# A change to a kernel

A Trainium2 kernel in Tile for eight cores. Each change is traced through the code before it is run; then its result is given, and at the end why.

## The inputs

From the reference program:

~~~python
kernel_name = 'mk_prb_d1_jaxref_r4_38bd3c'
_drawn_inputs = setup_float32
def setup_float32(seed: int=0):
    np.random.seed(seed)
    _w = jnp.asarray
    def _L0_attn_setup():
        import jax, jax.numpy as jnp
        import numpy as np
        K_FACTOR = 0.5
        key = jax.random.key(0)
        k1, k2, k3, k4 = jax.random.split(key, 4)
        B, S, H, I = (1, 512, 1024, 2752)
        x = jax.random.normal(k1, (B, S, H), dtype=jnp.float32)
        w_gate = jax.random.normal(k2, (I, H), dtype=jnp.float32) * 0.02
        w_up = jax.random.normal(k3, (I, H), dtype=jnp.float32) * 0.02
        w_down = jax.random.normal(k4, (H, I), dtype=jnp.float32) * 0.02
        return {'x': x, 'w_gate': w_gate, 'w_up': w_up, 'w_down': w_down}
    _L0_attn_in = _L0_attn_setup()
    def _L0_ffn_setup():
        import jax, jax.numpy as jnp
        import numpy as np
        HID, INT, LAT, NE, K = (1024, 2048, 512, 8, 2)
        LN_EPS = 1e-05
        def _layernorm(x, gamma, beta):
            mu = jnp.mean(x, axis=-1, keepdims=True)
            var = jnp.var(x, axis=-1, keepdims=True)
            return (x - mu) * jax.lax.rsqrt(var + LN_EPS) * gamma + beta
        key = jax.random.key(0)
        ks = jax.random.split(key, 8)
        s = lambda d: 1.0 / np.sqrt(d)
        return {'hidden_states': jax.random.normal(ks[0], (4, 512, HID), jnp.float32), 'gate_w': jax.random.normal(ks[1], (HID, NE), jnp.float32) * s(HID), 'up_w': jax.random.normal(ks[2], (HID, INT), jnp.float32) * s(HID), 'down_w': jax.random.normal(ks[3], (INT, HID), jnp.float32) * s(INT), 'fc1_w': jax.random.normal(ks[4], (HID, LAT), jnp.float32) * s(HID), 'fc2_w': jax.random.normal(ks[5], (LAT, HID), jnp.float32) * s(LAT), 'expert_w': jax.random.normal(ks[6], (LAT, LAT), jnp.float32), 'ln_gamma': jnp.ones((HID,), jnp.float32), 'ln_beta': jnp.zeros((HID,), jnp.float32)}
    _L0_ffn_in = _L0_ffn_setup()
    _d = {'L0_attn_x': _L0_attn_in['x'], 'L0_attn_w_gate': _L0_attn_in['w_gate'], 'L0_attn_w_up': _L0_attn_in['w_up'], 'L0_attn_w_down': _L0_attn_in['w_down'], 'L0_ffn_gate_w': _L0_ffn_in['gate_w'], 'L0_ffn_up_w': _L0_ffn_in['up_w'], 'L0_ffn_down_w': _L0_ffn_in['down_w'], 'L0_ffn_fc1_w': _L0_ffn_in['fc1_w'], 'L0_ffn_fc2_w': _L0_ffn_in['fc2_w'], 'L0_ffn_expert_w': _L0_ffn_in['expert_w'], 'L0_ffn_ln_gamma': _L0_ffn_in['ln_gamma'], 'L0_ffn_ln_beta': _L0_ffn_in['ln_beta']}
    _x0 = _d['L0_attn_x']
    _d['L0_attn_x'] = jax.random.normal(jax.random.fold_in(jax.random.key(0), 1), (4, 512, 1024), dtype=_x0.dtype)
    del _x0
    return _d
def setup_float32(seed=0):
    import zlib
    import numpy as np
    out = dict(_drawn_inputs(seed))
    spreads = {'L0_ffn_ln_gamma': (1.0, 0.2), 'L0_ffn_ln_beta': (0.0, 0.1)}
    factors = {}
    for name, (base, spread) in spreads.items():
        noise = np.random.default_rng([zlib.crc32(name.encode()), seed]).standard_normal(out[name].shape)
        drawn = base * np.exp(spread * noise) if base else spread * noise
        out[name] = jnp.asarray(drawn.astype(out[name].dtype))
    for name, factor in factors.items():
        out[name] = (out[name] * factor).astype(out[name].dtype)
    return out
def setup_inputs():
    return {k: jnp.asarray(v).astype(jnp.bfloat16) for k, v in setup_float32(0).items()}
~~~

## The kernel

This version passes the check below.

~~~python
from concourse import mybir
import concourse.bass as bass
from concourse.libnrt import PhysicalAddress, get_dma_mask_from_physical, logical_to_physical_core_id
AF = mybir.ActivationFunctionType
ALU = mybir.AluOpType
BF = mybir.dt.bfloat16
F32 = mybir.dt.float32
I16 = mybir.dt.int16
KB = 1024
I_DIM = 2752
NCH = 22
KEEP0 = 1376
FIRST, SECOND = 1, 0
PARTS = (
    (FIRST, 0, 512),
    (FIRST, 512, 512),
    (SECOND, 0, 256),
    (SECOND, 256, 256),
    (SECOND, 512, 256),
    (SECOND, 768, 128),
)
HALVES = (slice(0, 64), slice(64, 128))
ALL = slice(0, 128)
STORES = (
    (FIRST, 0, 256, ALL),
    (FIRST, 256, 256, ALL),
    (FIRST, 512, 512, ALL),
    (SECOND, 0, 256, ALL),
    (SECOND, 256, 256, ALL),
    (SECOND, 512, 256, ALL),
    (SECOND, 768, 256, HALVES[0]),
    (SECOND, 768, 256, HALVES[1]),
)
NCHUNKS = [(0, 256), (256, 256), (512, 512), (1024, 512), (1536, 512), (2048, 512), (2560, 192)]
GP = [(0, 256), (256, 256), (512, 512), (1024, 512), (1536, 512), (2048, 512), (2560, 192)]
DP = [(0, 8), (8, 15), (15, 22)]
UP = [(2560, 192), (0, 256), (256, 512), (768, 512), (1280, 512), (1792, 512), (2304, 256)]
NWARM = 18
GROUPS = [list(range(8))]
def input_shard_spec():
    a8 = ("core_a", "core_b", "hbm")
    return {
        "L0_attn_x": (("core_a", "core_b"), "hbm", None),
        "L0_attn_w_gate": (None, a8),
        "L0_attn_w_up": (None, a8),
        "L0_attn_w_down": (a8, None),
        "L0_ffn_fc1_w": (a8, None),
    }
def kernel(tc, ins, outs):
    nc = tc.nc
    x_d = ins["L0_attn_x"][0, :, :].rearrange("(t p) h -> p t h", p=128)
    with tc.sbuf_pool(name="arena", bufs=1) as ar, tc.sbuf_pool(name="small", bufs=1) as sm, tc.psum_pool(
        name="mm", bufs=8
    ) as pm, tc.manual_schedule():
        gT = ar.tile([128, 8, I_DIM + 8], BF, name="gT", offset=0)
        dT = ar.tile([128, 8, NCH, 128], BF, name="dT", offset=0)
        uT = ar.tile([128, 8, I_DIM], BF, name="uT", offset=44 * KB)
        fin = ar.tile([128, 2, 8, 1024], BF, name="fin", offset=44 * KB)
        y = ar.tile([128, 2, 1024], F32, name="y", offset=76 * KB)
        upw = ar.tile([128, 8, 2048], BF, name="upw", offset=88 * KB)
        dnw = [ar.tile([128, 4, 1024], BF, name="dnw%d" % i, offset=(88 + 8 * i) * KB) for i in range(4)]
        fold = ar.tile([128, 8, 512], BF, name="fold", offset=56 * KB)
        fold_r = ar.tile([128, 512], BF, name="fold_r", offset=64 * KB)
        fc2 = ar.tile([128, 4, 1024], BF, name="fc2", offset=48 * KB)
        sfd = ar.tile([128, 2 * NCH + 7, 128], BF, name="sfd", offset=128 * KB)
        SO = (0, NCH + 1)
        sT = [sfd[:, o : o + NCH, :] for o in SO]
        f_T = sfd[:, 2 * NCH + 1 : 2 * NCH + 5, :]
        S0 = 128 * KB + 256 * (2 * NCH + 7)
        W5 = 5632
        AB = 2 * I_DIM
        s_s = ar.tile([128, NCH * 128 + 128], BF, name="s0", offset=S0)
        s_f = ar.tile([128, NCH * 128 + 768], BF, name="s1", offset=S0 + W5 + 256)
        s_t = [s_s, s_f]
        u_x = [s_s[:, 2816:2944], s_f[:, 3456:3584]]
        rl = ar.tile([128, 2, 512], BF, name="rl", offset=S0 + W5 + 256)
        S0 += 256 + 1536
        ab = [ar.tile([128, I_DIM], BF, name="ab%d" % t, offset=S0 + 2 * W5 + t * AB) for t in range(2)]
        pT = ar.tile([128, NCH, 256], BF, name="pT", offset=S0 + 2 * W5 + 2 * AB)
        junk = [ar.tile([128, I_DIM], BF, name="junk%d" % t, offset=S0 + 4 * W5 + (2 + t) * AB) for t in range(2)]
        gam = ar.tile([128, 1024], BF, name="gam", offset=124 * KB)
        bet = ar.tile([128, 1024], BF, name="bet", offset=126 * KB)
        rows = ar.tile([128, 2, 1024], BF, name="rows", offset=84 * KB)
        g_T = ar.tile([128, I_DIM], BF, name="g_T", offset=S0 + 4 * W5 + 3 * AB)
        u_T = ar.tile([128, I_DIM], BF, name="u_T", offset=S0 + 4 * W5 + 4 * AB)
        d_T = ar.tile([128, NCH, 128], BF, name="d_T", offset=S0 + 4 * W5 + 4 * AB)
        R0 = S0 + 5 * W5 + 4 * AB
        xT = ar.tile([128, 8, 256], BF, name="xT", offset=R0)
        hT = ar.tile([128, 16, 256], BF, name="hT", offset=R0 + 4 * KB)
        exw = ar.tile([128, 4, 512], BF, name="exw", offset=116 * KB)
        eo = ar.tile([128, 4, 256], BF, name="eo", offset=84 * KB)
        x1 = ar.tile([128, 2, 1024], BF, name="x1", offset=120 * KB)
        xj = ar.tile([128, 4, 512], BF, name="xj", offset=S0 + 2 * W5)
        xr = ar.tile([128, 8, 258], BF, name="xr", offset=S0 + 2 * W5 + AB)
        P0 = S0 + 2 * W5 + 2 * AB
        muB = ar.tile([128, 256], F32, name="muB", offset=P0)
        dhi = ar.tile([128, 2, 128], BF, name="dhi", offset=P0 + KB)
        dlo = ar.tile([128, 2, 128], BF, name="dlo", offset=P0 + KB + 512)
        z = [ar.tile([128, 256], F32, name="z%d" % b, offset=P0 + (2 + b) * KB) for b in range(2)]
        idn = sm.tile([128, 128], BF, name="idn")
        ones = sm.tile([128, 128], BF, name="ones")
        G0 = S0 + 4 * W5 + 2 * AB
        diag = ar.tile([128, 128], BF, name="diag", offset=G0)
        thrB = [ar.tile([128, 128], BF, name="thrB%d" % t, offset=G0 + 256 * (t + 1)) for t in range(2)]
        mhalf = sm.tile([128, 1], F32, name="mhalf")
        st = sm.tile([128, 2, 2, 6], F32, name="st")
        mv = sm.tile([128, 2, 2], F32, name="mv")
        rstd = sm.tile([128, 2], F32, name="rstd")
        mean = sm.tile([128, 2, 2], F32, name="mean")
        mu = sm.tile([128, 2], F32, name="mu")
        ncs = sm.tile([128, 4], F32, name="ncs")
        rs = sm.tile([128, 2], F32, name="rs")
        rs2 = sm.tile([128, 2], F32, name="rs2")
        lg = sm.tile([128, 2, 8], F32, name="lg")
        t8 = sm.tile([128, 2, 8], F32, name="t8")
        rw = sm.tile([128, 2], F32, name="rw")
        cand = sm.tile([128, 1], F32, name="cand")
        cnt = sm.tile([128, 1], F32, name="cnt")
        okb = sm.tile([128, 1], F32, name="okb")
        nb = sm.tile([128, 1], F32, name="nb")
        asum = sm.tile([128, 1], F32, name="asum")
        q = sm.tile([128, 1], F32, name="q")
        scr = sm.tile([128, 16], BF, name="scr")
        thr = [sm.tile([128, 1], I16, name="thr%d" % t) for t in range(2)]
        def after(first, load):
            tc.add_manual_dep(
                load.ins,
                first.ins.name,
                mybir.DependencyInfo(mybir.DependencyClass.Sync, mybir.DependencyReason.DATA),
                reason="behind the exchange",
            )
        upw_d = ins["L0_ffn_up_w"][:, :].rearrange("(c p) f -> p c f", p=128)
        def upw_load(lo, n, c=0, cn=8):
            return nc.sync.dma_start(out=upw[:, c : c + cn, lo : lo + n], in_=upw_d[:, c : c + cn, lo : lo + n])
        for t in range(2):
            for h in range(2):
                nc.sync.dma_start(out=x1[:, t, 512 * h : 512 * h + 512], in_=x_d[:, t, 512 * h : 512 * h + 512])
        for c in range(0, 8, 2):
            upw_load(0, 256, c, 2)
        upw_load(256, 256, 0, 4)
        upw_load(256, 256, 4, 4)
        for i, n in enumerate(("L0_ffn_ln_gamma", "L0_ffn_ln_beta")):
            nc.sync.dma_start(out=rows[0:1, i, :], in_=ins[n][None, :])
        upw_load(512, 256, 0, 4)
        upw_load(512, 256, 4, 4)
        upw_load(768, 256)
        upw_load(1024, 256)
        upw_load(1280, 256, 0, 4)
        nc.sync.dma_start_transpose(out=g_T[:, None, :], in_=ins["L0_attn_w_gate"][:, :])
        upw_load(1280, 256, 4, 4)
        upw_load(1536, 256, 0, 4)
        upw_load(1536, 256, 4, 4)
        upw_load(1792, 256, 0, 4)
        def mm_tile():
            return pm.tile([128, 512], F32, name="mmp")
        def tr_tile():
            return pm.tile([128, 8, 128], BF, name="mmp")
        nc.gpsimd.memset(ones[:], 1.0)
        nc.gpsimd.memset(idn[:], 0.0)
        nc.gpsimd.affine_select(
            out=idn[:], in_=idn[:], pattern=[[-1, 128]], compare_op=ALU.not_equal, fill=1.0, base=0, channel_multiplier=1
        )
        nc.gpsimd.memset(mhalf[:], -0.5)
        nc.vector.memset(xr[:, :, 256:257], -1.0)
        nc.vector.memset(cand[:], 16384.0)
        nc.vector.memset(nb[:], 0.5 - 16384.0)
        def bn(src, t, c):
            nc.vector.bn_stats(out=st[:, t, c, :], in_=src[:, t, 512 * c : 512 * c + 512])
        def ln_scale(t, dst):
            r = dst[:, t : t + 1]
            nc.vector.bn_aggr(out=mv[:, t, :], in_=st[:, t, :, :])
            nc.gpsimd.tensor_scalar(out=r, in0=mv[:, t, 1:2], scalar1=1e-5, scalar2=None, op0=ALU.add)
            nc.gpsimd.tensor_tensor(out=r, in0=r, in1=mhalf[:], op=ALU.pow)
        def ln_norm(dst, src, t, lo=0, hi=1024, op1=ALU.mult):
            nc.vector.tensor_scalar(
                out=dst[:, t, lo:hi],
                in0=src[:, t, lo:hi],
                scalar1=mv[:, t, 0:1],
                scalar2=rstd[:, t : t + 1],
                op0=ALU.subtract,
                op1=op1,
            )
        warm = mm_tile()
        for i in range(NWARM):
            nc.tensor.matmul(warm[:, 0:128], lhsT=ones[:], rhs=ones[:], start=(i == 0), stop=(i == NWARM - 1))
        def x_sum(t, h):
            sl = slice(512 * h, 512 * h + 512)
            nc.vector.tensor_scalar(
                out=xj[:, 2 * t + h, :],
                in0=x1[:, t, sl],
                scalar1=1.0 / 1024,
                scalar2=None,
                op0=ALU.mult,
                op1=ALU.add,
                accum_out=mean[:, t, h : h + 1],
            )
        def x_transpose(t, c, n):
            tp = tr_tile()
            for k in range(n):
                h = 128 * (c + k)
                nc.tensor.transpose(tp[:, k, :], x1[:, t, h : h + 128], idn[:])
            return tp
        tps = {}
        for t, h in ((0, 0), (0, 1), (1, 0)):
            x_sum(t, h)
        for t, c, n in ((0, 0, 4), (0, 4, 4), (1, 0, 2), (1, 2, 2), (1, 4, 4)):
            tps[t, c] = x_transpose(t, c, n)
        for t, c, n in ((0, 0, 4), (1, 0, 2), (1, 2, 2), (0, 4, 4), (1, 4, 4)):
            ev = nc.vector.tensor_copy if (t, c) == (1, 0) else nc.scalar.copy
            ev(out=xr[:, c : c + n, 128 * t : 128 * t + 128], in_=tps[t, c][:, 0:n, :])
        x_sum(1, 1)
        nc.vector.tensor_tensor(out=mu[:], in0=mean[:, :, 0], in1=mean[:, :, 1], op=ALU.add)
        for t in range(2):
            nc.vector.tensor_scalar(
                out=dhi[:, t, :], in0=idn[:], scalar1=mu[:, t : t + 1], scalar2=None, op0=ALU.mult
            )
        for t in range(2):
            nc.vector.scalar_tensor_tensor(
                out=dlo[:, t, :], in0=idn[:], scalar=mu[:, t : t + 1], in1=dhi[:, t, :], op0=ALU.mult, op1=ALU.subtract
            )
        def x_var(t):
            bn(x1, t, 0)
            bn(x1, t, 1)
            ln_scale(t, rs)
        x_var(0)
        def raw_mm(ps, i, cs):
            for c in cs:
                nc.tensor.matmul(
                    ps[:, 0:257],
                    lhsT=upw[:, c, 128 * i : 128 * i + 128],
                    rhs=xr[:, c, 0:257],
                    start=(c == 0),
                    stop=(c == 7),
                )
        early = [mm_tile() for i in range(4)]
        for c in (0, 2):
            for i in range(2):
                raw_mm(early[i], i, range(c, c + 2))
        ps = mm_tile()
        for t in range(2):
            for k, d in enumerate((dhi, dlo)):
                nc.tensor.matmul(
                    ps[:, 128 * t : 128 * t + 128], lhsT=ones[:], rhs=d[:, t, :], start=(k == 0), stop=(k == 1)
                )
        nc.scalar.copy(out=muB[:], in_=ps[:, 0:256])
        for c in (4, 6):
            for i in range(2):
                raw_mm(early[i], i, range(c, c + 2))
        for cs in (range(4), range(4, 8)):
            for i in range(2, 4):
                raw_mm(early[i], i, cs)
        for c in range(0, 8, 2):
            nc.vector.tensor_tensor(
                out=xT[:, c : c + 2, :],
                in0=xr[:, c : c + 2, 0:256],
                in1=muB[:, None, :].to_broadcast([128, 2, 256]),
                op=ALU.subtract,
            )
        x_var(1)
        nc.gpsimd.tensor_tensor(out=rs2[:], in0=rs[:], in1=rs[:], op=ALU.mult)
        for i, ps in enumerate(early):
            nc.scalar.copy(out=ncs[:, i : i + 1], in_=ps[:, 256:257])
            nc.vector.scalar_tensor_tensor(
                out=z[i % 2][:], in0=muB[:], scalar=ncs[:, i : i + 1], in1=ps[:, 0:256], op0=ALU.mult, op1=ALU.add
            )
            nc.vector.scalar_tensor_tensor(
                out=hT[:, i, :], in0=z[i % 2][:], scalar=0.0, in1=z[i % 2][:], op0=ALU.max, op1=ALU.mult
            )
        def gcast(cc, k, dst, src, o, n):
            inc = cc.remote_dma_broadcast_einops(
                dst[:, :, o : o + n], src[:, o : o + n], remote_sem=cc.sems[k], repeat="R p f -> S p R f"
            )
            cc.wait_inc(cc.sems[k], inc, acquire=[dst[:, :, o : o + n]])
        with tc.collective(replica_groups=GROUPS, shared_outs=[gT[:, :, 0:I_DIM]], sems=len(GP)) as cc:
            for i, (o, n) in enumerate(GP):
                gcast(cc, i, gT, g_T, o, n)
        nc.gpsimd.partition_broadcast(gam[:], rows[0:1, 0, :])
        nc.gpsimd.partition_broadcast(bet[:], rows[0:1, 1, :])
        g_in = nc.gpsimd.tensor_copy(out=scr[:, 0:11], in_=gT[:, 0, 0:I_DIM:256])
        def up_mm(ps, j, b, lo, n, cs=range(8), at=None):
            at = 256 * b if at is None else at
            i = 2 * j + b
            for c in cs:
                m = nc.tensor.matmul(
                    ps[:, at + lo : at + lo + n],
                    lhsT=upw[:, c, 128 * i : 128 * i + 128],
                    rhs=xT[:, c, lo : lo + n],
                    start=(c == 0),
                    stop=(c == 7),
                )
            return m
        def up_out(ps, j):
            a = nc.scalar.activation(out=rl[:, j % 2, :], in_=ps[:], func=AF.Relu)
            nc.vector.tensor_tensor(
                out=hT[:, 2 * j : 2 * j + 2, :].rearrange("p a b -> p (a b)"), in0=ps[:], in1=rl[:, j % 2, :], op=ALU.mult
            )
            return a
        def up_split(j):
            split = [mm_tile() for b in range(2)]
            for cs in (range(4), range(4, 8)):
                for b in range(2):
                    m = up_mm(split[b], j, b, 0, 256, cs, 0)
                if (j, cs[0]) == (5, 0):
                    after(m, upw_load(1792, 256, 4, 4))
            for b, ps in enumerate(split):
                r = rl[:, j % 2, 256 * b : 256 * b + 256]
                nc.scalar.activation(out=r, in_=ps[:, 0:256], func=AF.Relu)
                nc.vector.tensor_tensor(out=hT[:, 2 * j + b, :], in0=ps[:, 0:256], in1=r, op=ALU.mult)
        up_split(2)
        for j in range(3, 5):
            ps = mm_tile()
            for b in range(2):
                up_mm(ps, j, b, 0, 256)
            up_out(ps, j)
        for j in range(5, 8):
            up_split(j)
        def proj(t, w, o, n):
            ps = mm_tile()
            for c in range(8):
                nc.tensor.matmul(
                    ps[:, 0:n],
                    lhsT=xT[:, c, 128 * t : 128 * t + 128],
                    rhs=w[:, c, o : o + n],
                    start=(c == 0),
                    stop=(c == 7),
                )
            return ps
        def gate(t, k):
            o, n = NCHUNKS[k]
            ps = proj(t, gT, o, n if n > 192 else 200)
            if n == 192:
                nc.vector.tensor_copy(out=lg[:, t, :], in_=ps[:, 192:200])
            for lo, m, at in ((0, n, o),) if n > 192 else ((0, 192, o), (128, 64, o + 192)):
                a = nc.scalar.activation(out=s_t[t][:, at : at + m], in_=ps[:, lo : lo + m], func=AF.Silu, scale=rs[:, t : t + 1])
            nc.vector.tensor_scalar(
                out=ab[t][:, o : o + n].bitcast(I16),
                in0=s_t[t][:, o : o + n].bitcast(I16),
                scalar1=0x7FFF,
                scalar2=None,
                op0=ALU.bitwise_and,
            )
            return a
        def d_search(t):
            bit = 16384
            while bit >= 1:
                nc.vector.tensor_scalar(
                    out=junk[0][:].bitcast(I16),
                    in0=ab[t][:].bitcast(I16),
                    scalar1=cand[:],
                    scalar2=None,
                    op0=ALU.is_lt,
                    op1=ALU.add,
                    accum_out=cnt[:],
                )
                nc.vector.tensor_scalar(
                    out=okb[:], in0=cnt[:], scalar1=float(KEEP0), scalar2=float(bit), op0=ALU.is_le, op1=ALU.mult
                )
                last = bit == 1
                nc.vector.scalar_tensor_tensor(
                    out=thr[t][:] if last else cand[:],
                    in0=okb[:],
                    scalar=-1.0 if last else -bit / 2.0,
                    in1=cand[:],
                    op0=ALU.add,
                    op1=ALU.add,
                )
                bit //= 2
                yield
        def a_search(t):
            bit = 16384
            while bit >= 1:
                nc.scalar.activation(
                    out=junk[1][:], in_=ab[t][:].bitcast(I16), func=AF.Sign, bias=nb[:], scale=1.0, accum_out=asum[:]
                )
                nc.scalar.activation(out=q[:], in_=asum[:], func=AF.Sign, bias=1.0, scale=1.0)
                if bit > 1:
                    nc.scalar.activation(out=nb[:], in_=q[:], func=AF.Identity, bias=nb[:], scale=-bit / 2.0)
                bit //= 2
                yield
        ds, as_ = d_search(FIRST), a_search(SECOND)
        def dstep(n=1):
            for _ in range(n):
                next(ds, None)
        def astep(n=1):
            for _ in range(n):
                next(as_, None)
        for k in range(3):
            sent = gate(SECOND, k)
            gate(FIRST, k)
        after(
            sent,
            nc.sync.dma_start(
                out=gT[:, :, I_DIM : I_DIM + 8], in_=ins["L0_ffn_gate_w"][:, :].rearrange("(c p) f -> p c f", p=128)
            ),
        )
        nc.sync.dma_start(out=s_f[:, 2816:3328], in_=ins["L0_ffn_fc1_w"][:, :])
        for at in (3328, 3392):
            nc.sync.dma_start(out=s_f[:, at : at + 64], in_=ins["L0_attn_w_down"][:, 2688:2752])
        for k in range(3, 7):
            gate(SECOND, k)
        astep()
        gate(FIRST, 3)
        astep()
        gate(FIRST, 4)
        gate(FIRST, 5)
        gate(FIRST, 6)
        def after_u(load):
            after(u_in, load)
        dnw_d = ins["L0_ffn_down_w"][:, :].rearrange("(c p) f -> p c f", p=128)
        def dnw_load(i, lo=0, hi=4):
            return nc.sync.dma_start(out=dnw[i][:, lo:hi, :], in_=dnw_d[:, 4 * i + lo : 4 * i + hi, :])
        after(sent, dnw_load(0, 0, 2))
        after(g_in, nc.sync.dma_start_transpose(out=u_T[:, None, :], in_=ins["L0_attn_w_up"][:, :]))
        dnw_load(0, 2, 4)
        with tc.collective(replica_groups=GROUPS, shared_outs=[uT[:]], sems=len(UP)) as cc:
            for i, (o, n) in enumerate(UP):
                gcast(cc, i, uT, u_T, o, n)
        u_in = nc.gpsimd.tensor_copy(out=scr[:, 0:6], in_=uT[:, 0, 200:I_DIM:500])
        def u_rows(ps, i, at):
            for c in range(8):
                nc.tensor.matmul(
                    ps[:, at : at + 256],
                    lhsT=uT[:, c, 128 * i : 128 * i + 128],
                    rhs=xT[:, c, :],
                    start=(c == 0),
                    stop=(c == 7),
                )
        for jj in range(-1, 10):
            ps = mm_tile()
            if jj < 0:
                for t in range(2):
                    for c in range(8):
                        nc.tensor.matmul(
                            ps[:, 256 + 64 * t : 320 + 64 * t],
                            lhsT=xT[:, c, 128 * t : 128 * t + 128],
                            rhs=uT[:, c, 2688:2752],
                            start=(c == 0),
                            stop=(c == 7),
                        )
                u_rows(ps, 20, 0)
                for t in range(2):
                    for at in (0, 64):
                        nc.scalar.copy(out=u_x[t][:, at : at + 64], in_=ps[:, 256 + 64 * t : 320 + 64 * t])
                ev = nc.scalar.copy(out=pT[:, 20, :], in_=ps[:, 0:256])
                exw_d = ins["L0_ffn_expert_w"][:, :].rearrange("(c p) f -> p c f", p=128)
                after(ev, nc.sync.dma_start(out=exw[:], in_=exw_d))
            else:
                u_rows(ps, 2 * jj, 0)
                u_rows(ps, 2 * jj + 1, 256)
                ev = nc.scalar.copy(out=pT[:, 2 * jj : 2 * jj + 2, :].rearrange("p a b -> p (a b)"), in_=ps[:])
                if jj == 2:
                    after(ev, dnw_load(1, 0, 2))
                    dnw_load(1, 2, 4)
                    after_u(nc.sync.dma_start_transpose(out=sfd[:, NCH + 1 :, :], in_=s_f[:]))
                    after_u(nc.sync.dma_start_transpose(out=d_T[:, 0:21, :], in_=ins["L0_attn_w_down"][:, 0:2688]))
                    after_u(nc.sync.dma_start_transpose(out=sfd[:, 0 : NCH + 1, :], in_=s_s[:]))
                    nc.gpsimd.tensor_copy(out=d_T[:, 21, :], in_=sfd[:, 2 * NCH + 5, :])
                    for t, c in ((FIRST, 2 * NCH + 6), (SECOND, NCH)):
                        nc.gpsimd.tensor_copy(out=pT[:, 21, 128 * t : 128 * t + 128], in_=sfd[:, c, :])
                    dnw_load(2, 0, 2)
                    dnw_load(2, 2, 4)
            if jj % 2:
                astep()
        ps = mm_tile()
        for k in range(4):
            nc.tensor.matmul(ps[:], lhsT=f_T[:, k, :], rhs=exw[:, k, :], start=(k == 0), stop=(k == 3))
        fold_out = nc.scalar.copy(out=fold_r[:], in_=ps[:])
        with tc.collective(replica_groups=GROUPS, shared_outs=[dT[:], fold[:]], sems=len(DP) + 1) as cc:
            inc = cc.remote_dma_broadcast_einops(
                fold[:], fold_r[:], remote_sem=cc.sems[len(DP)], repeat="R p f -> S p R f"
            )
            cc.wait_inc(cc.sems[len(DP)], inc, acquire=[fold[:]])
            def latent(src, w, dst, kk, j):
                ps = mm_tile()
                for b in range(2):
                    m = 2 * j + b
                    for c in range(kk):
                        nc.tensor.matmul(
                            ps[:, 256 * b : 256 * b + 256],
                            lhsT=w[:, c, 128 * m : 128 * m + 128],
                            rhs=src[:, c, :],
                            start=(c == 0),
                            stop=(c == kk - 1),
                        )
                nc.vector.tensor_copy(out=dst[:, 2 * j : 2 * j + 2, :].rearrange("p a b -> p (a b)"), in_=ps[:])
            astep()
            dstep(15)
            def on_diag(t):
                nc.vector.tensor_tensor(
                    out=diag[:], in0=idn[:], in1=thr[t][:].bitcast(BF).to_broadcast([128, 128]), op=ALU.mult
                )
            on_diag(FIRST)
            for t in range(2):
                nc.vector.max(out=t8[:, t, :], in_=lg[:, t, :])
                nc.vector.tensor_scalar(
                    out=rw[:, t : t + 1],
                    in0=t8[:, t, 0:1],
                    scalar1=t8[:, t, 1:2],
                    scalar2=rs2[:, t : t + 1],
                    op0=ALU.add,
                    op1=ALU.mult,
                )
            def ffn_down(pss, t, c0, c1):
                for c in range(c0, c1):
                    for hh in range(2):
                        m = nc.tensor.matmul(
                            pss[hh][:],
                            lhsT=hT[:, c, 128 * t : 128 * t + 128],
                            rhs=dnw[c // 4][:, c % 4, 512 * hh : 512 * hh + 512],
                            start=(c == 0),
                            stop=(c == 15),
                        )
                return m
            def shared_out(pss, t):
                for hh in range(2):
                    o = y[:, t, 512 * hh : 512 * hh + 512]
                    r = rs2[:, t : t + 1]
                    if t == FIRST:
                        nc.scalar.activation(out=o, in_=pss[hh][:], func=AF.Identity, scale=r)
                    else:
                        nc.vector.tensor_scalar(out=o, in0=pss[hh][:], scalar1=r, scalar2=None, op0=ALU.mult)
            def routed(t):
                for hh in range(2):
                    ps = mm_tile()
                    for c in range(4):
                        nc.tensor.matmul(
                            ps[:],
                            lhsT=eo[:, c, 128 * t : 128 * t + 128],
                            rhs=fc2[:, c, 512 * hh : 512 * hh + 512],
                            start=(c == 0),
                            stop=(c == 3),
                        )
                    sl = slice(512 * hh, 512 * hh + 512)
                    nc.vector.scalar_tensor_tensor(
                        out=y[:, t, sl], in0=ps[:], scalar=rw[:, t : t + 1], in1=y[:, t, sl], op0=ALU.mult, op1=ALU.add
                    )
            def signed(t):
                nc.vector.tensor_tensor(
                    out=pT[:, :, 128 * t : 128 * t + 128],
                    in0=pT[:, :, 128 * t : 128 * t + 128],
                    in1=sT[t],
                    op=ALU.mult,
                )
                sb = sT[t].bitcast(I16)
                nc.vector.tensor_scalar(out=sb, in0=sb, scalar1=0x7FFF, scalar2=None, op0=ALU.bitwise_and)
            def spread(t):
                ps = mm_tile()
                nc.tensor.matmul(ps[:, 0:128], lhsT=ones[:], rhs=diag[:], start=True, stop=True)
                return ps
            def mask(t, ps):
                nc.vector.tensor_copy(out=thrB[t][:], in_=ps[:, 0:128])
                for lo, hi in ((0, 6), (6, 14), (14, 22)) if t == FIRST else ((14, 22), (0, 6), (6, 14)):
                    if lo != 0:
                        yield
                    m = sT[t][:, lo:hi, :]
                    p = pT[:, lo:hi, 128 * t : 128 * t + 128]
                    nc.vector.tensor_tensor(
                        out=m, in0=m, in1=thrB[t][:, None, :].to_broadcast([128, hi - lo, 128]), op=ALU.is_ge
                    )
                    nc.vector.tensor_tensor(out=p, in0=p, in1=m, op=ALU.mult)
            def ln_in(t):
                bn(y, t, 0)
                bn(y, t, 1)
                ln_scale(t, rstd)
            def ln_out(t):
                nc.gpsimd.tensor_tensor(out=y[:, t, :], in0=y[:, t, :], in1=gam[:], op=ALU.mult)
                nc.gpsimd.tensor_tensor(out=y[:, t, :], in0=y[:, t, :], in1=x1[:, t, :], op=ALU.add)
            def ln_all(t):
                for a, b, op0, op1 in (
                    (mv[:, t, 0:1], gam[:], ALU.subtract, ALU.mult),
                    (rstd[:, t : t + 1], x1[:, t, :], ALU.mult, ALU.add),
                ):
                    nc.vector.scalar_tensor_tensor(
                        out=y[:, t, :], in0=y[:, t, :], scalar=a, in1=b, op0=op0, op1=op1
                    )
            signed(FIRST)
            def d_piece(i, first):
                lo, hi = DP[i]
                inc = cc.remote_dma_broadcast_einops(
                    dT[:, :, lo:hi, :].rearrange("p r c f -> p r (c f)"),
                    d_T[:, lo:hi, :].rearrange("p c f -> p (c f)"),
                    remote_sem=cc.sems[i],
                    repeat="R p f -> S p R f",
                )
                after(first, cc.last_trigger)
                cc.wait_inc(cc.sems[i], inc, acquire=[dT[:, :, lo:hi, :]])
            astep(3)
            sh = [[mm_tile() for hh in range(2)] for t in range(2)]
            m = ffn_down(sh[FIRST], FIRST, 0, 8)
            after(m, dnw_load(3))
            m = ffn_down(sh[SECOND], SECOND, 0, 8)
            fc2_d = ins["L0_ffn_fc2_w"][:, :].rearrange("(c p) f -> p c f", p=128)
            after(m, nc.sync.dma_start(out=fc2[:], in_=fc2_d))
            m = ffn_down(sh[FIRST], FIRST, 8, 12)
            d_piece(0, m)
            m = ffn_down(sh[FIRST], FIRST, 12, 16)
            for i in range(1, len(DP)):
                d_piece(i, m)
            for t in range(2):
                nc.gpsimd.tensor_tensor(out=x1[:, t, :], in0=bet[:], in1=x1[:, t, :], op=ALU.add)
            tps = spread(FIRST)
            signed(SECOND)
            masks = mask(FIRST, tps)
            next(masks)
            shared_out(sh[FIRST], FIRST)
            ffn_down(sh[SECOND], SECOND, 8, 12)
            latent(xT, fold, eo, 8, 0)
            next(masks)
            latent(xT, fold, eo, 8, 1)
            next(masks, None)
            ffn_down(sh[SECOND], SECOND, 12, 16)
            shared_out(sh[SECOND], SECOND)
            astep(15)
        routed(FIRST)
        ln_in(FIRST)
        routed(SECOND)
        nc.vector.scalar_tensor_tensor(
            out=thr[SECOND][:], in0=q[:], scalar=0.5, in1=nb[:], op0=ALU.mult, op1=ALU.subtract
        )
        on_diag(SECOND)
        ln_norm(y, y, FIRST)
        ln_out(FIRST)
        ln_in(SECOND)
        o_d = outs[0].rearrange("a b h -> (a b) h").rearrange("(r t p) h -> p t r h", t=2, p=128)
        def down(i, ps, c, rows=slice(0, 128), start=False, stop=False):
            t, lo, n = PARTS[i]
            nc.tensor.matmul(
                ps[:, 0:n],
                lhsT=pT[rows, c, 128 * t : 128 * t + 128],
                rhs=dT[rows, lo // 128 : -(-(lo + n) // 128), c, lo % 128 : lo % 128 + min(n, 128)],
                start=start,
                stop=stop,
            )
        def down_half(ps, c, h, rows=slice(0, 128), start=False, stop=False):
            for g in HALVES:
                nc.tensor.matmul(
                    ps[g, 0:64],
                    lhsT=pT[rows, c, 128 * SECOND + h.start : 128 * SECOND + h.stop],
                    rhs=dT[rows, 7, c, g],
                    start=start,
                    stop=stop,
                )
        sends = []
        def final(o, rows, t, sl, ps, k):
            nc.vector.scalar_tensor_tensor(
                out=fin[rows, t, 0, sl], in0=ps, scalar=rs[rows, t : t + 1], in1=y[rows, t, sl], op0=ALU.mult, op1=ALU.add
            )
            if o is not None:
                sends.append((t, o, rows, k))
        def down_out(i, ps):
            t, lo, n = PARTS[i]
            step = 128 if (t, lo) == (SECOND, 512) else 256
            for at in range(0, n, step):
                m = min(n, step)
                sl = slice(lo + at, lo + at + m)
                k = next(k for k, p in enumerate(STORES) if p[0] == t and p[1] <= sl.start < p[1] + p[2])
                final(sl, ALL, t, sl, ps[:, at : at + m], k)
        def half_out(ps, h, k):
            for g in HALVES:
                o = slice(896, 1024) if g.start else None
                final(o, h, SECOND, slice(896 + g.start, 896 + g.stop), ps[g, 0:64], k)
        with tc.collective(replica_groups=GROUPS, shared_outs=[fin[:, :, 1:8, :]], sems=len(STORES)) as cc:
            acc = [mm_tile() for i in range(2)]
            for c in range(14):
                for i in range(2):
                    if (c, i) == (6, 0):
                        tps = spread(SECOND)
                        for _ in mask(SECOND, tps):
                            pass
                    down(i, acc[i], c, start=c == 0)
            acc += [mm_tile() for i in range(2, len(PARTS))]
            tails = [mm_tile() for h in HALVES]
            for i, ps in enumerate(acc):
                half = 64 * (i % 2)
                down(i, ps, 21, slice(half, half + 64), start=i > 1)
            for h, ps in zip(HALVES, tails):
                down_half(ps, 21, h, h, start=True)
            for i in range(2):
                for c in range(14, 21):
                    down(i, acc[i], c, stop=c == 20)
            for i in range(2):
                down_out(i, acc[i])
            ln_all(SECOND)
            for i in range(2, len(PARTS)):
                for c in range(21):
                    down(i, acc[i], c, stop=c == 20)
                down_out(i, acc[i])
            for k, (h, ps) in enumerate(zip(HALVES, tails)):
                for c in range(21):
                    down_half(ps, c, h, stop=c == 20)
                half_out(ps, h, 6 + k)
            for arm in tc.SwitchCoreId([mybir.EngineType.Pool, mybir.EngineType.SP], n=512):
                rank = arm.logical % 8
                first = arm.logical - rank
                phys = [logical_to_physical_core_id(first + r, arm.node_id_4, trn_type="TRN2") for r in range(8)]
                masks = [get_dma_mask_from_physical(p, phys[0]) for p in phys]
                if rank == 0:
                    cc.wait_entry_barrier(synchronizes=[fin[:, :, 1:8, :]])
                to = PhysicalAddress.from_phys(phys[0])
                for k, (t, lo, n, rows) in enumerate(STORES):
                    if rank == 0:
                        sl = slice(lo, lo + n)
                        mine = [p for p in sends if p[3] == k]
                        cc.wait_inc(
                            cc.sems[k],
                            len(mine) * sum(m.bit_count() for m in masks[1:]),
                            acquire=[fin[p[2], t, 1:8, p[1]] for p in mine],
                        )
                        nc.sync.dma_start(out=o_d[rows, t, :, sl], in_=fin[rows, t, :, sl])
                for t, sl, rows, k in sends:
                    if rank != 0:
                        cc.remote_dma(
                            fin[rows, t, rank, sl],
                            fin[rows, t, 0, sl],
                            remote_sem=cc.sems[k],
                            pid=to.pnc,
                            routing_id=to.rid,
                            dma_engine_mask=masks[rank],
                        )
~~~

## The check

Each version is built for the chip and then run in the instruction-level simulator with its race detector on. The run must end, and the outputs must be finite and agree with the reference within bounds. A version can fail by a data race, a semaphore race, a deadlock, NaN or inf, wrong values, a read of memory that it has not written, or a refusal by the build. The simulator fills memory that was never written with NaN and refuses most reads of bytes that still belong to an earlier tile. Tile gives a tile its slot at its first write; tiles of one tag take their slots in the order in which the code first writes them, while other ready work may be reordered; a deadlock over slots is found when the kernel is built.

## Change 1, to the kernel above

~~~diff
--- before.py
+++ after.py
@@ -16,7 +16,8 @@
     (FIRST, 512, 512),
     (SECOND, 0, 256),
     (SECOND, 256, 256),
-    (SECOND, 512, 256),
+    (SECOND, 512, 128),
+    (SECOND, 640, 128),
     (SECOND, 768, 128),
 )
 HALVES = (slice(0, 64), slice(64, 128))
@@ -649,9 +650,8 @@
                 sends.append((t, o, rows, k))
         def down_out(i, ps):
             t, lo, n = PARTS[i]
-            step = 128 if (t, lo) == (SECOND, 512) else 256
-            for at in range(0, n, step):
-                m = min(n, step)
+            for at in range(0, n, 256):
+                m = min(n, 256)
                 sl = slice(lo + at, lo + at + m)
                 k = next(k for k, p in enumerate(STORES) if p[0] == t and p[1] <= sl.start < p[1] + p[2])
                 final(sl, ALL, t, sl, ps[:, at : at + m], k)
@@ -668,13 +668,12 @@
                         for _ in mask(SECOND, tps):
                             pass
                     down(i, acc[i], c, start=c == 0)
-            acc += [mm_tile() for i in range(2, len(PARTS))]
+            acc += [mm_tile() for i in range(2, len(PARTS) - 1)]
+            acc.insert(5, acc[4][:, 128:256])
             tails = [mm_tile() for h in HALVES]
             for i, ps in enumerate(acc):
                 half = 64 * (i % 2)
                 down(i, ps, 21, slice(half, half + 64), start=i > 1)
-            for h, ps in zip(HALVES, tails):
-                down_half(ps, 21, h, h, start=True)
             for i in range(2):
                 for c in range(14, 21):
                     down(i, acc[i], c, stop=c == 20)
@@ -685,6 +684,8 @@
                 for c in range(21):
                     down(i, acc[i], c, stop=c == 20)
                 down_out(i, acc[i])
+            for h, ps in zip(HALVES, tails):
+                down_half(ps, 21, h, h, start=True)
             for k, (h, ps) in enumerate(zip(HALVES, tails)):
                 for c in range(21):
                     down_half(ps, c, h, stop=c == 20)
~~~

### Trace

1. Hunks in order.
- `PARTS`: `(SECOND, 512, 256)` becomes `(SECOND, 512, 128)` and `(SECOND, 640, 128)`, giving seven parts.
- `down_out`: the special step of 128 goes; every part is evacuated in pieces of at most 256.
- `acc`: tag `mmp`, four tiles for `range(2, 6)`; `acc.insert(5, acc[4][:, 128:256])` makes index 5 a view of index 4's tile.
- The `down_half(ps, 21, h, h, start=True)` loop leaves its old place.
- The same loop reappears after the part loop, before the tails' chunks 0..20.

2. Indices first. After `+=` the list has 2 + 4 = 6 tiles; the insert pushes the last to index 6. `acc[4]` serves (SECOND, 512), `acc[5]` its columns 128:256 for (SECOND, 640), and `acc[6]` serves (SECOND, 768). `down` takes `ps[:, 0:n]` with n = 128, which fits the 128-wide view. For part 5, `lo // 128` = 5, the end is 6 and the inner slice is 0:128, so `dT` is read at r = 5: in range.

3. Do eight slots suffice? Two `acc`, four more and two `tails` make 8, as before with `bufs=8`. The tails are first written later, still last in the order. Their bank demand comes after `acc[0]` and `acc[1]` are evacuated, so the move adds no slot wait. Closed by the count.

4. Do stores and sends still match? Part 4 gives slice 512:640 and part 5 gives 640:768; `p[1] <= sl.start < p[1] + p[2]` places both in store 5, which spans 512..768. The old step of 128 made the same two sends. Part 6 at 768 goes to store 6, with `ALL` rows, as the old part 5 did. `len(mine)` is therefore 2 for store 5 before and after, and the wait count follows from the list itself.

5. Which half does chunk 21 use? `half = 64 * (i % 2)`: part 4 uses rows 0:64, part 5 rows 64:128, part 6 rows 0:64 (its old index 5 used 64:128). Both halves hold the same 64 values: `for at in (3328, 3392)` loads the same w_down columns twice, and `u_x` and `gate` write their last 64 columns twice. The new half of part 6 is sound.

6. What does `start` do to the shared bank? The first loop issues, with `start=i > 1`:
- i = 4: rows 0:64, start=True, output columns 0:128. The bank's bits clear, product 21 lands, bits of 0:128 are set.
- i = 5: rows 64:128, start=True, output columns 128:256 of the same 2 KiB bank, all 128 partitions. The Trainium skill's PSUM page says a first matmul clears the written bits over the whole bank in each quadrant it writes, leaving data alone. Bits of 0:128 are now clear; 128:256 are set.
- i = 6 goes to another bank.

7. Then the part loop. For i = 4, c = 0 runs `down(i, acc[i], c, stop=c == 20)` with start False on columns 0:128. The bits are clear, so product 0 overwrites chunk 21's product instead of adding. c = 1..20 accumulate normally. Part 4 ends as the sum over chunks 0..20 only. For i = 5 the bits at 128:256 stayed set, since part 4's later matmuls carry no start; its sum is complete.

8. How large is the loss? Chunk 21 is 64 of 2752 rows of the contraction, about 2.3% of the energy, so roughly 15% of the size of the down projection, on columns 512:640 of every SECOND row of every core. The rest of the output (residual and layernorm) dilutes it: with weights of 0.02 the projection is perhaps 0.2 and the error about 0.03, far above bf16 rounding of these elements. The bounds are not printed, so a loose bound is a residual doubt.

9. Is there also a bank conflict? Matmuls i = 4 and i = 5 sit adjacent on the queue, one on rows 0:64 and one on 64:128, both into one bank. The skill's PSUM page warns that different row tiles may not write one bank at the same time and that software must prevent it. Nothing printed separates them. Whether the race detector models two row tiles of TensorE is not visible. The vector read of part 4 against part 5's matmuls is a cross-engine pair on one tile, which Tile's bank tracking orders.

10. Tails: `down_half` with start writes partitions 0:64 then 64:128 of one tail bank, disjoint quadrants, so neither clears the other. Each start still precedes its chunks 0..20. The move is harmless.

11. Weighing: the lost chunk 21 of part 4 follows on every schedule from queue order. The row-tile overlap is a second route that might be reported earlier as a conflict. The forecast is finite but wrong values in SECOND's columns 512:640.

Verdict before the run: it gives wrong values (chance of passing: 9 in 100).

### Result

The version failed with a data race.

~~~text
concourse.bass_interp.WorkerRaceCondition: Worker process crashed during simulation: 3 (exit code 1), 5 (exit code 1), 6 (exit code 1), 8 (exit code 1)
Worker 3 raised bass_rust.PsumBankConflict: PSUM bank conflict (core 2): PE WRITE(mmp_1192) and the earlier PE WRITE(mmp_1192) both use PSUM bank 5, partitions 0-31, and nothing orders them: the earlier instruction is PE instruction #1226 and engine PE is only synchronized with PE instructions through #1184. PSUM collision: two Tensor Engine matmuls from different row tiles (stationary operands at SBUF partitions 0 and 64, tiling mode 64x128) write the same PSUM bank quadrant (partitions 0-127 and 0-127) without ordering. The PE array runs different row tiles of one tiling mode concurrently; o [cut]
Prior Instruction I-1200 :  PE Matmult out=[dt.float32@mmp_1192_set:[[512, 128], [1, 128]]] in=[dt.bfloat16@dT_106_set+13952:[[22528, 64], [1, 128]], dt.bfloat16@pT_124_set+5376:[[5632, 64], [1, 128]]] start_tensor_calc=True stop_tensor_calc=False tile_size=(64, 128) tile_position=(0, 0) ldweights=False  layer=timed_kernel
Current Instruction I-1201 :  PE Matmult out=[dt.float32@mmp_1192_set+128:[[512, 128], [1, 128]]] in=[dt.bfloat16@dT_106_set+1458560:[[22528, 64], [1, 128]], dt.bfloat16@pT_124_set+365824:[[5632, 64], [1, 128]]] start_tensor_calc=True stop_tensor_calc=False tile_size=(64, 128) tile_position=(64, 0) ldweights=False  layer=timed_kernel
Prior Instruction Traceback:
File "kernel.py", line 676, in kernel
down(i, ps, 21, slice(half, half + 64), start=i > 1)
File "kernel.py", line 628, in down
nc.tensor.matmul(
~~~

## Trying a fix

Step 9 found it: I-1200 and I-1201 are chunk 21 of parts 4 and 5, row tiles 0 and 64 into `mmp_1192`, bank 5, unordered. Giving part 5 rows 0:64 after part 4's evacuation cures this, and also the cleared bits of steps 6 and 7.

~~~diff
--- before.py
+++ after.py
@@ -673,4 +673,6 @@
             tails = [mm_tile() for h in HALVES]
             for i, ps in enumerate(acc):
+                if i == 5:
+                    continue
                 half = 64 * (i % 2)
                 down(i, ps, 21, slice(half, half + 64), start=i > 1)
@@ -682,4 +684,6 @@
             ln_all(SECOND)
             for i in range(2, len(PARTS)):
+                if i == 5:
+                    down(i, acc[i], 21, HALVES[0], start=True)
                 for c in range(21):
                     down(i, acc[i], c, stop=c == 20)
~~~

Both parts now use row tile 0 for chunk 21, and part 5's start comes after part 4's sum is complete, so no open partial sum loses its bits. Part 5's first matmul must still wait for the vector read of part 4 in the same bank, which Tile's bank tracking orders. The number of tiles stays at eight, and rows 0:64 hold the same values as 64:128. The moved tails are the small remaining risk. Chance of passing: 88 in 100.

The patched version passed the check.

The run confirms that the patched version passes; it was not run on a chip. The patch cures the fault and keeps the split, the shared bank and the later tails. It gives up the early issue of part 5's chunk 21, which now waits for part 4's evacuation. No run tested rows 0:64 and the later start separately, so neither is proven sufficient alone. By steps 6 and 7, rows 0:64 alone, with the start left in the first loop, would still clear part 4's bits. The eight tiles of the try are the accumulators and tails; `spread(SECOND)` takes a ninth of the same tag, which `mask` reads before the later accumulators are written.

## Why change 1 failed

The rule, from the message and the Trainium skill's PSUM page: TensorE runs different row tiles of one tiling mode concurrently, so software must order their writes to one bank × quadrant; disjoint columns and queue order do not. Before the change every part owned its tile, so adjacent row tiles wrote different banks. A chip would be harmed too: that page reports error 1004 on trn2 at four or more fp32 columns per matmul.

The trace in hindsight. Step 9 found the exact pair and the rule, then left it with "Whether the race detector models two row tiles of TensorE is not visible." The check runs with its race detector on and nothing in the code orders the pair, so the conflict should have been forecast first. The result counts it as a data race.

Step 11 called this "a second route" and ranked the lost chunk 21 first as following "on every schedule". The conflict is equally independent of schedule: parts 4 and 5 are issued back to back with opposite halves and no wait between. It also comes earlier, because the loss needs part 4's c = 0, issued only in the later part loop.

The written-bits argument in steps 6 and 7 agrees with the zero-region rule quoted there, but no run shows the loss: the simulation stopped before any result. The patched version avoids it while sharing the bank, since part 5's start comes after part 4's sum is complete and read. The sizes in step 8 are estimates that no run shows. Step 3's count leaves out the tile of `spread(SECOND)`, a ninth of the tag; `mask` reads that tile before the later accumulators are written, so the slots still suffice. The stores and chunk-21 halves in steps 4 and 5 hold, as do the indices in step 2.

To carry over. When a change packs two accumulators into one PSUM bank, check which SBUF rows each matmul contracts: matmuls on rows 0:64 and 64:128 are different row tiles, and where two of one tiling mode write a common quadrant of the bank neither disjoint columns nor queue order keeps them apart. Order the writes, or give each row tile its own bank. Then check whether the second `start` clears the first group's bits.
